# A change to a kernel

A Trainium2 kernel in Tile for eight cores. Each change is traced through the code before it is run; then its result is given, and at the end why.

## The inputs

From the reference program:

~~~python
kernel_name = 'mk_seq_preln_d1_jaxref_r8_227589'
~~~

The reference program's inputs, by name, type and shape, before any split over the cores:

~~~text
L0_attn_x: bfloat16 [8, 512, 128]
L0_attn_qkv_w: bfloat16 [384, 128]
L0_attn_qkv_b: bfloat16 [384]
L0_attn_proj_w: bfloat16 [128, 128]
L0_attn_proj_b: bfloat16 [128]
L0_ffn_Wqkv: bfloat16 [6, 128, 3072]
L0_ffn_q_scale: bfloat16 [6, 64]
L0_ffn_k_scale: bfloat16 [6, 64]
L0_ffn_Wo: bfloat16 [6, 1024, 128]
L0_ffn_ln_g: bfloat16 [6, 128]
L0_ffn_ln_b: bfloat16 [6, 128]
L0_ffn_W1: bfloat16 [6, 128, 682]
L0_ffn_b1: bfloat16 [6, 682]
L0_ffn_W2: bfloat16 [6, 341, 128]
L0_ffn_b2: bfloat16 [6, 128]
~~~

## The kernel

This version passes the check below.

~~~python
import numpy as np
import ml_dtypes
import concourse.bass as bass
import concourse.tile as tile
from concourse import mybir
from concourse.kernels.custom_comms.mesh import tile_mesh_allgather_device
BF = mybir.dt.bfloat16
F32 = mybir.dt.float32
ACTF = mybir.ActivationFunctionType
ALU = mybir.AluOpType
AX = mybir.AxisListType
NEG = -1.0e30
DEPTH = 6
DI = 341
SCORE_LIMIT = 300.0
SCORE_LIMIT0 = 500.0
LAG = 14
def input_shard_spec():
    return {"L0_attn_x": (("core_a", "core_b", "hbm"), None, None)}
def _const_pack():
    cols, off = [], {}
    def put(name, a):
        a = np.asarray(a, np.float64)
        assert a.shape[0] == 128
        off[name] = (sum(c.shape[1] for c in cols), a.shape[1])
        cols.append(a)
    I = np.eye(128)
    put("ident", I)
    R = np.zeros((128, 128))
    for h in range(16):
        for f in range(4):
            R[h * 8 + 4 + f, h * 8 + f] = -1.0
            R[h * 8 + f, h * 8 + 4 + f] = 1.0
    put("rot8", R)
    put("center", I - 1.0 / 128)
    put("mean", np.full((128, 128), 1.0 / 128))
    m = np.zeros((128, 128))
    for b in range(32):
        for a in range(64):
            ok = (b <= a) if a < 32 else (a - 32 <= b)
            if not ok:
                m[b, a] = m[b, 64 + a] = NEG
    put("lmask", m)
    w = np.zeros((128, 128))
    w[0, 0:32] = NEG
    put("w0mask", w)
    c = np.where(np.arange(128)[:, None] < np.arange(128)[None, :], NEG, 0.0)
    put("cmask", c)
    fr = 1.0 / 10000.0 ** (np.arange(4) / 4.0)
    ang = fr[np.arange(128) % 4][:, None] * np.arange(512)[None, :]
    put("cos8", np.cos(ang))
    put("sin8", np.sin(ang))
    j = (np.arange(128) // 8) % 4
    put("hsel", (j[:, None] == np.arange(4)[None, :]).astype(float))
    put("hblk", np.kron(np.eye(16), np.ones((8, 8))))
    o = np.zeros((128, 256))
    o[0] = 1.0
    put("row0", o)
    return np.concatenate(cols, 1).astype(ml_dtypes.bfloat16), off
def _rope_pack():
    half = np.arange(0, 64, 2, dtype=np.float64)
    inv = 1.0 / 10000.0 ** (half / 64)
    base = (half + 0.4 * 64) / (1.4 * 64)
    def block(pos, sgn):
        M = np.zeros((64, 64))
        s = base ** (sgn * pos / 16.0)
        c, sn = np.cos(pos * inv) * s, np.sin(pos * inv) * s
        i = np.arange(32)
        M[i, i] = c
        M[i + 32, i] = -sn
        M[i + 32, i + 32] = c
        M[i, i + 32] = sn
        B = np.zeros((128, 128))
        B[:64, :64] = M
        B[64:, 64:] = M
        return B
    q = np.stack([block(p, 1.0) for p in range(64)], 1)
    k = np.stack([block(p, -1.0) for p in range(-32, 64)], 1)
    return np.concatenate([q, k], 1).reshape(128, -1).astype(ml_dtypes.bfloat16)
def kernel(tc, ins, outs):
    nc = tc.nc
    PE, V, S, G, SP = nc.tensor, nc.vector, nc.scalar, nc.gpsimd, nc.sync
    from contextlib import ExitStack
    with ExitStack() as ctx:
        const = ctx.enter_context(tc.sbuf_pool(name="const", bufs=1))
        work = ctx.enter_context(tc.sbuf_pool(name="work", bufs=2))
        psA = ctx.enter_context(tc.psum_pool(name="psA", bufs=3))
        psB = ctx.enter_context(tc.psum_pool(name="psB", bufs=2))
        l0ctx = ExitStack()
        l0 = l0ctx.enter_context(tc.sbuf_pool(name="l0", bufs=1))
        S.preload_act_table_set("natural_log_exp_and_others")
        def load_x(pool):
            t = pool.tile([128, 4, 128], BF, name="x_sb")
            SP.dma_start(out=t[:], in_=ins["L0_attn_x"][0].rearrange("(t p) c -> p t c", p=128))
            return t
        def load_w0(pool):
            t = pool.tile([128, 3, 128], BF, name="qkvw")
            SP.dma_start(out=t[:], in_=ins["L0_attn_qkv_w"].rearrange("(s p) c -> p s c", p=128))
            u = pool.tile([128, 128], BF, name="pw")
            SP.dma_start(out=u[:], in_=ins["L0_attn_proj_w"][:, :])
            return t, u
        x_sb = load_x(l0)
        cnp, off = _const_pack()
        cdr = nc.inline_tensor(cnp, name="kconst")
        ct = const.tile([128, cnp.shape[1]], BF, name="ct")
        SP.dma_start(out=ct[:], in_=cdr[:, :])
        def C(name, a=None, b=None):
            o, n = off[name]
            a = 0 if a is None else a
            b = n if b is None else b
            return ct[:, o + a:o + b]
        qkvw, pw = load_w0(l0)
        bcol = const.tile([128, 4], BF, name="bcol")
        SP.dma_start(out=bcol[:, 0:3], in_=ins["L0_attn_qkv_b"].rearrange("(s p) -> p s", p=128))
        SP.dma_start(out=bcol[:, 3:4], in_=ins["L0_attn_proj_b"].rearrange("(p o) -> p o", o=1))
        qs = const.tile([128, 2, DEPTH], BF, name="qs")
        for hp in range(2):
            SP.dma_start(out=qs[64 * hp:64 * hp + 64, 0, :], in_=ins["L0_ffn_q_scale"].rearrange("l d -> d l"))
            SP.dma_start(out=qs[64 * hp:64 * hp + 64, 1, :], in_=ins["L0_ffn_k_scale"].rearrange("l d -> d l"))
        gb = const.tile([128, 3, DEPTH], BF, name="gb")
        for i, k in enumerate(("L0_ffn_ln_g", "L0_ffn_ln_b", "L0_ffn_b2")):
            SP.dma_start(out=gb[:, i, :], in_=ins[k].rearrange("l d -> d l"))
        mq = const.tile([128, 160, 128], BF, name="mq")
        rdr = nc.inline_tensor(_rope_pack(), name="krope")
        NW = 2
        wqkv = [const.tile([128, 3072], BF, name=f"wqkv{l}") for l in range(NW)] * 3
        wo = [const.tile([128, 8, 128], BF, name=f"wo{l}") for l in range(NW)] * 3
        w1 = [const.tile([128, 2, 384], BF, name=f"w1_{l}") for l in range(NW)] * 3
        w2 = [const.tile([128, 3, 128], BF, name=f"w2_{l}") for l in range(NW)] * 3
        b1r = [const.tile([128, 2, 384], BF, name=f"b1r{l}") for l in range(NW)] * 3
        for l in range(NW):
            G.memset(b1r[l][:], 0.0)
            G.memset(w1[l][:, :, DI:384], 0.0)
            G.memset(w2[l][:, 2, :], 0.0)
        rope_loaded = []
        def load_layer(l):
            SP.dma_start(out=wqkv[l][:], in_=ins["L0_ffn_Wqkv"][l])
            if l == 0 and not rope_loaded:
                rope_loaded.append(1)
                SP.dma_start(out=mq[:].rearrange("p a b -> p (a b)"), in_=rdr[:, :])
            SP.dma_start(out=wo[l][:], in_=ins["L0_ffn_Wo"][l].rearrange("(p k) n -> k p n", k=128))
            SP.dma_start(out=w1[l][:, :, 0:DI], in_=ins["L0_ffn_W1"][l].rearrange("k (s c) -> k s c", s=2))
            SP.dma_start(out=b1r[l][0:1, :, 0:DI], in_=ins["L0_ffn_b1"][l:l + 1].rearrange("o (s c) -> o s c", s=2))
            SP.dma_start(out=w2[l][:, 0:2, :], in_=ins["L0_ffn_W2"][l][0:256].rearrange("(c k) n -> k c n", k=128))
            SP.dma_start(out=w2[l][0:DI - 256, 2, :], in_=ins["L0_ffn_W2"][l][256:DI])
        load_layer(0)
        load_layer(1)
        eps = const.tile([128, 1], F32, name="eps")
        V.memset(eps[:], 1e-5)
        qsc = const.tile([128, 2, DEPTH], F32, name="qsc")
        sgn = const.tile([128, 2, DEPTH], F32, name="sgn")
        V.tensor_scalar(out=sgn[:], in0=qs[:], scalar1=0.0, scalar2=2.0, op0=ALU.is_ge, op1=ALU.mult)
        V.tensor_scalar(out=sgn[:], in0=sgn[:], scalar1=-1.0, scalar2=None, op0=ALU.add)
        V.tensor_tensor(out=qsc[:], in0=qs[:], in1=sgn[:], op=ALU.mult)
        V.tensor_scalar(out=qsc[:], in0=qsc[:], scalar1=1e-12, scalar2=None, op0=ALU.max)
        V.tensor_tensor(out=qsc[:], in0=qsc[:], in1=sgn[:], op=ALU.mult)
        iq2 = const.tile([128, 2, DEPTH], F32, name="iq2")
        V.tensor_tensor(out=iq2[:], in0=qsc[:], in1=qsc[:], op=ALU.mult)
        V.reciprocal(out=iq2[:], in_=iq2[:])
        sel = const.tile([128, 2, DEPTH, 2], BF, name="sel")
        V.memset(sel[:], 0.0)
        def fill_sel(w):
            for hp in range(2):
                V.tensor_copy(out=sel[64 * hp:64 * hp + 64, :, :, hp], in_=w[64 * hp:64 * hp + 64])
        ql = const.tile([DEPTH, 2, 64], BF, name="ql")
        SP.dma_start(out=ql[:, 0, :], in_=ins["L0_ffn_q_scale"][:, :])
        SP.dma_start(out=ql[:, 1, :], in_=ins["L0_ffn_k_scale"][:, :])
        qa = const.tile([DEPTH, 2, 64], F32, name="qa")
        V.scalar_tensor_tensor(out=qa[:], in0=ql[:], scalar=-1.0, in1=ql[:], op0=ALU.mult, op1=ALU.max)
        V.tensor_tensor(out=qa[:, :, 0:32], in0=qa[:, :, 0:32], in1=qa[:, :, 32:64], op=ALU.max)
        V.tensor_tensor(out=qa[:, 0, 0:32], in0=qa[:, 0, 0:32], in1=qa[:, 1, 0:32], op=ALU.mult)
        qb = const.tile([DEPTH, 1], F32, name="qb")
        V.tensor_reduce(out=qb[:], in_=qa[:, 0, 0:32], axis=AX.X, op=ALU.max)
        qd = const.tile([DEPTH, DEPTH], BF, name="qd")
        V.tensor_scalar(out=qd[:], in0=C("ident")[0:DEPTH, 0:DEPTH], scalar1=qb[:, 0:1], scalar2=8.25 * 128, op0=ALU.mult, op1=ALU.mult)
        fb = const.tile([128, 2, DEPTH], F32, name="fb")
        okl = const.tile([128, DEPTH], F32, name="okl")
        iqf = const.tile([128, 2, DEPTH], F32, name="iqf")
        def bounds():
            bps = psB.tile([128, 512], F32, tag="B")
            mm(bps[:, 0:DEPTH], C("mean")[0:DEPTH, :], qd[:])
            V.tensor_scalar(out=okl[:], in0=bps[:, 0:DEPTH], scalar1=SCORE_LIMIT, scalar2=None, op0=ALU.is_le)
            V.tensor_scalar(out=fb[:, 0], in0=bps[:, 0:DEPTH], scalar1=1.0 / 80, scalar2=1.0, op0=ALU.mult, op1=ALU.max)
            V.tensor_scalar(out=fb[:, 1], in0=okl[:], scalar1=-1.0, scalar2=1.0, op0=ALU.mult, op1=ALU.add)
            V.tensor_tensor(out=fb[:, 0], in0=fb[:, 0], in1=fb[:, 1], op=ALU.mult)
            V.tensor_tensor(out=fb[:, 0], in0=fb[:, 0], in1=okl[:], op=ALU.add)
            V.tensor_tensor(out=fb[:, 1], in0=fb[:, 0], in1=fb[:, 0], op=ALU.mult)
            V.tensor_copy(out=iqf[:, 1], in_=iq2[:, 1])
            V.tensor_tensor(out=iqf[:, 0], in0=iq2[:, 0], in1=fb[:, 1], op=ALU.mult)
            fill_sel(iqf)
        kn = [const.tile([128, 8, 544], BF, name=f"kn{i}") for i in range(2)]
        vn = [const.tile([128, 4, 16, 65], BF, name="vn")] * 2
        vs = [const.tile([128, 4, 16, 65], BF, name="vs")] * 2
        xsb = [const.tile([128, 513], BF, name=f"xsb{i}") for i in range(4)]
        for i in range(2):
            G.memset(kn[i][:, :, 0:32], 0.0)
        G.memset(vn[0][:, :, :, 64:65], 1.0)
        G.memset(vs[0][0:32, 0], 0.0)
        for i in range(4):
            G.memset(xsb[i][64:128, 0:1], 0.0)
        rall = const.tile([128, DEPTH, 2, 2, 2, 8], F32, name="rall")
        r0all = const.tile([128, 4, 16], F32, name="r0all")
        def mm(out, lhsT, rhs, start=True, stop=True):
            return PE.matmul(out, lhsT, rhs, start=start, stop=stop, skip_group_check=True)
        bR = const.tile([128, 2], F32, name="bR")
        hs32 = const.tile([128, 4], F32, name="hs32")
        x1 = const.tile([128, 512], F32, name="x1")
        x1b = const.tile([128, 512], BF, name="x1b")
        z = const.tile([128, 2, 512], F32, name="z")
        bv32 = const.tile([128, 1], F32, name="bv32")
        bp32 = const.tile([128, 1], F32, name="bp32")
        V.tensor_copy(out=bv32[:], in_=bcol[:, 2:3])
        V.tensor_copy(out=bp32[:], in_=bcol[:, 3:4])
        g32 = const.tile([128, 3, DEPTH], F32, name="g32")
        V.tensor_copy(out=g32[:], in_=gb[:])
        ok = const.tile([128, 8], F32, name="ok")
        def ln_stats(src, n, pool=work):
            xc = psB.tile([128, 512], F32, tag="B")
            mm(xc[:, 0:n], C("center"), src)
            sq = pool.tile([128, n], BF, tag="lnsq")
            S.activation(sq[:, 0:n], xc[:, 0:n], ACTF.Square)
            var = psB.tile([128, 512], F32, tag="B")
            mm(var[:, 0:n], C("mean"), sq[:, 0:n])
            lnv = pool.tile([128, n], F32, tag="lnv")
            S.activation(lnv[:, 0:n], var[:, 0:n], ACTF.Ln, bias=eps[:, 0:1])
            rstd = pool.tile([128, n], F32, tag="rstd")
            S.activation(rstd[:, 0:n], lnv[:, 0:n], ACTF.Exp, scale=-0.5)
            return xc, rstd
        def build(l0, x_sb, qkvw, pw, safe):
            def to_rows(st_src):
                st = l0.tile([128, 512], F32, tag="lnv")
                V.tensor_copy(out=st[:], in_=st_src)
                tp = psA.tile([128, 1024], F32, tag="A", name="tp")
                for n in range(4):
                    PE.transpose(tp[:, 128 * n:128 * n + 128], st[:, 128 * n:128 * n + 128], id32[:])
                return tp[:, 0:512].rearrange("p (n k) -> p n k", n=4)
            def exp_rows(dst, rows, m, scale):
                d = l0.tile([128, 512], F32, tag="lnv")
                V.tensor_tensor(out=d[:].rearrange("p (a k) -> p a k", k=m.shape[2]), in0=rows, in1=m, op=ALU.subtract)
                pt = l0.tile([128, 512], BF, tag="lnsq")
                S.activation(pt[:], d[:], ACTF.Exp, scale=scale)
                tb = psB.tile([128, 1024], BF, tag="B", name="tb")
                for n in range(4):
                    PE.transpose(tb[:, 128 * n:128 * n + 128], pt[:, 128 * n:128 * n + 128], C("ident"))
                V.tensor_copy(out=dst, in_=tb[:, 0:512])
            if safe:
                V.tensor_copy(out=hs32[:], in_=C("hsel"))
            else:
                wsq = l0.tile([128, 2, 128], BF, tag="t1", name="wsq")
                V.tensor_tensor(out=wsq[:], in0=qkvw[:, 0:2], in1=qkvw[:, 0:2], op=ALU.mult)
                wn = l0.tile([128, 6], F32, name="wn")
                V.tensor_reduce(out=wn[:, 0:1], in_=wsq[:].rearrange("p a b -> p (a b)"), axis=AX.X, op=ALU.add)
                V.tensor_tensor(out=wn[:, 1:3], in0=bcol[:, 0:2], in1=bcol[:, 0:2], op=ALU.mult)
                V.tensor_tensor(out=wn[:, 1:2], in0=wn[:, 1:2], in1=wn[:, 2:3], op=ALU.add)
                wb = l0.tile([128, 1], BF, name="wb")
                V.tensor_tensor(out=wb[:], in0=wn[:, 0:1], in1=wn[:, 1:2], op=ALU.add)
                hps = psB.tile([128, 512], F32, tag="B", name="hps")
                mm(hps[:, 0:1], C("hblk"), wb[:])
                V.tensor_scalar(out=wn[:, 3:4], in0=hps[:, 0:1], scalar1=130 * 0.5 / float(np.sqrt(8.0)), scalar2=None, op0=ALU.mult)
                V.tensor_scalar(out=ok[:, 0:1], in0=wn[:, 3:4], scalar1=SCORE_LIMIT0, scalar2=None, op0=ALU.is_le)
                V.tensor_scalar(out=wn[:, 4:5], in0=wn[:, 3:4], scalar1=1.0 / 80, scalar2=1.0, op0=ALU.mult, op1=ALU.max)
                V.reciprocal(out=wn[:, 4:5], in_=wn[:, 4:5])
                V.tensor_tensor(out=wn[:, 5:6], in0=ok[:, 0:1], in1=wn[:, 4:5], op=ALU.max)
                V.tensor_scalar(out=hs32[:], in0=C("hsel"), scalar1=wn[:, 5:6], scalar2=None, op0=ALU.mult)
            xT_ps = psB.tile([128, 1024], BF, tag="B")
            for t in range(4):
                PE.transpose(xT_ps[:, 128 * t:128 * t + 128], x_sb[:, t, :], C("ident"))
            xT = l0.tile([128, 512], BF, name="xT")
            V.tensor_copy(out=xT[:], in_=xT_ps[:, 0:512])
            wt_ps = psA.tile([128, 1024], F32, tag="A")
            for i, (src, rot) in enumerate(((0, "ident"), (1, "ident"), (2, "ident"), (0, "rot8"), (1, "rot8"))):
                mm(wt_ps[:, 128 * i:128 * i + 128], qkvw[:, src, :], C(rot))
            mm(wt_ps[:, 640:768], pw[:], C("ident"))
            mm(wt_ps[:, 768:770], C("rot8"), bcol[:, 0:2])
            wT = l0.tile([128, 768], BF, name="wT")
            S.activation(wT[:], wt_ps[:, 0:768], ACTF.Copy)
            V.tensor_copy(out=bR[:], in_=wt_ps[:, 768:770])
            xc, rstd = ln_stats(xT[:], 512, l0)
            xn = l0.tile([128, 512], BF, name="xn")
            V.tensor_tensor(out=xn[:], in0=xc[:], in1=rstd[:], op=ALU.mult)
            qk8 = []
            for i in range(2):
                ps = psA.tile([128, 1024], F32, tag="A")
                mm(ps[:, 0:512], wT[:, 128 * i:128 * i + 128], xn[:])
                mm(ps[:, 512:1024], wT[:, 384 + 128 * i:512 + 128 * i], xn[:])
                t1 = l0.tile([128, 512], BF, tag="t1")
                t2 = l0.tile([128, 512], BF, tag="t2")
                V.scalar_tensor_tensor(out=t1[:], in0=ps[:, 0:512], scalar=bcol[:, i:i + 1], in1=C("cos8"), op0=ALU.add, op1=ALU.mult)
                V.scalar_tensor_tensor(out=t2[:], in0=ps[:, 512:1024], scalar=bR[:, i:i + 1], in1=C("sin8"), op0=ALU.add, op1=ALU.mult)
                r = l0.tile([128, 512], BF, name=f"qk8_{i}")
                V.tensor_tensor(out=r[:], in0=t1[:], in1=t2[:], op=ALU.add)
                qk8.append(r)
            q8, k8 = qk8
            if safe:
                id32 = l0.tile([128, 128], F32, tag="t1", name="id32")
                V.tensor_copy(out=id32[:], in_=C("ident"))
            km = l0.tile([128, 4, 512], BF, name="km")
            for j in range(4):
                V.tensor_scalar(out=km[:, j, :], in0=k8[:], scalar1=hs32[:, j:j + 1], scalar2=None, op0=ALU.mult)
            v8 = l0.tile([128, 4, 16, 9], BF, name="v8")
            G.memset(v8[:, :, :, 8:9], 1.0)
            v_ps = psB.tile([128, 512], F32, tag="B")
            for t in range(4):
                mm(v_ps[:, 128 * t:128 * t + 128], xn[:, 128 * t:128 * t + 128], wT[:, 256:384])
            S.activation(v8[:, :, :, 0:8], v_ps[:].rearrange("p (t h d) -> p t h d", t=4, h=16), ACTF.Copy)
            def write_xs(dst, half, fn):
                T0 = 256 * half
                fn(slice(0, 64), dst[0:64, T0:T0 + 256])
                fn(slice(64, 128), dst[64:128, T0 + 1:T0 + 257])
            def attn0(half):
                T0 = 256 * half
                o_ps = psA.tile([128, 2, 512], F32, tag="A")
                for i in range(2):
                    mm(o_ps[:, i, 0:144], C("lmask")[64:128], C("cos8", 0, 144)[64:128])
                nk = 2 * half + 2
                mx8 = work.tile([128, 2, 16], F32, tag="mx8", name="mx8", bufs=1) if safe else None
                for pas, gp, kt in [(a, b, c) for a in range(2 if safe else 1) for b in range(2) for c in range(nk)]:
                        diag2 = kt == nk - 1
                        diag1 = kt == nk - 2
                        w = 128 if diag2 else 256
                        per = 512 // w
                        for j0 in range(0, 4, per):
                            s = psA.tile([128, 1024], F32, tag="A")
                            for gg in range(2):
                                g = 2 * gp + gg
                                for jj in range(per):
                                    o = 512 * gg + jj * w
                                    mm(s[:, o:o + w], km[32 * g:32 * g + 32, j0 + jj, 128 * kt:128 * kt + 128],
                                       q8[32 * g:32 * g + 32, T0 + 256 - w:T0 + 256], stop=not (diag1 or diag2))
                                    if diag1 or diag2:
                                        mm(s[:, o:o + 128], C("cmask"), C("ident"), start=False)
                            blocks = [(gg, jj, qt) for gg in range(2) for jj in range(per) for qt in range(2)
                                      if not (diag2 and qt == 0)]
                            if safe and pas == 0:
                                mb = work.tile([128, 8], F32, tag="mb", bufs=1)
                                for gg in range(2):
                                    V.tensor_reduce(out=mb[:, 4 * gg:4 * gg + 4], in_=to_rows(s[:, 512 * gg:512 * gg + 512]), axis=AX.X, op=ALU.max)
                                for n, (gg, jj, qt) in enumerate(blocks):
                                    h = 4 * (2 * gp + gg) + j0 + jj
                                    m, v = mx8[:, qt, h:h + 1], mb[:, n:n + 1]
                                    if kt == 0:
                                        V.tensor_copy(out=m, in_=v)
                                    else:
                                        V.tensor_tensor(out=m, in0=m, in1=v, op=ALU.max)
                                continue
                            p = work.tile([128, 1024], BF, tag="p", bufs=2)
                            if safe:
                                mb = work.tile([128, 8], F32, tag="mb", bufs=1)
                                for n, (gg, jj, qt) in enumerate(blocks):
                                    h = 4 * (2 * gp + gg) + j0 + jj
                                    V.tensor_copy(out=mb[:, n:n + 1], in_=mx8[:, qt, h:h + 1])
                                for gg in range(2):
                                    exp_rows(p[:, 512 * gg:512 * gg + 512], to_rows(s[:, 512 * gg:512 * gg + 512]),
                                             mb[:, 4 * gg:4 * gg + 4].unsqueeze(2).broadcast_to([128, 4, 128]), float(1.0 / np.sqrt(8.0)))
                            else:
                                S.activation(p[:], s[:], ACTF.Exp, scale=float(1.0 / np.sqrt(8.0)))
                            for gg in range(2):
                                for jj in range(per):
                                    h = 4 * (2 * gp + gg) + j0 + jj
                                    for qt in range(2):
                                        if diag2 and qt == 0:
                                            continue
                                        o = 512 * gg + jj * w + (0 if diag2 else 128 * qt)
                                        mm(o_ps[:, qt, 9 * h:9 * h + 9], p[:, o:o + 128], v8[:, kt, h, :], start=False)
                on = work.tile([128, 2, 128], BF, tag="on8")
                rr = r0all[:, 2 * half:2 * half + 2, :]
                ov = o_ps[:, :, 0:144].rearrange("p q (h d) -> p q h d", h=16)
                V.reciprocal(out=rr, in_=ov[:, :, :, 8])
                for qt in range(2):
                    V.tensor_tensor(out=on[:, qt].rearrange("p (h d) -> p h d", h=16), in0=ov[:, qt, :, 0:8],
                                    in1=rr[:, qt].unsqueeze(2).broadcast_to([128, 16, 8]), op=ALU.mult)
                ot_ps = psB.tile([128, 1024], BF, tag="B")
                for qt in range(2):
                    PE.transpose(ot_ps[:, 128 * qt:128 * qt + 128], on[:, qt, :], C("ident"))
                ot = work.tile([128, 256], BF, tag="ot8")
                V.tensor_scalar(out=ot[:], in0=ot_ps[:, 0:256], scalar1=bv32[:, 0:1], scalar2=None, op0=ALU.add)
                y = psB.tile([128, 512], F32, tag="B")
                mm(y[:, 0:256], wT[:, 640:768], ot[:])
                tt = slice(T0, T0 + 256)
                V.scalar_tensor_tensor(out=x1[:, tt], in0=y[:, 0:256], scalar=bp32[:, 0:1], in1=xT[:, tt], op0=ALU.add, op1=ALU.add)
                V.tensor_copy(out=x1b[:, tt], in_=x1[:, tt])
                xc, rstd = ln_stats(x1b[:, tt], 256)
                write_xs(xsb[0], half, lambda sl, d: V.tensor_tensor(out=d, in0=xc[sl, 0:256], in1=rstd[sl, 0:256], op=ALU.mult))
                V.tensor_tensor(out=z[:, 0, tt], in0=xc[:, 0:256], in1=rstd[:, 0:256], op=ALU.mult)
            def layer_attn(l, half):
                T0 = 256 * half
                xs = xsb[(2 * l) % 4]
                xin = xs[:, T0:T0 + 256]
                K, VN, VS = kn[l % 2], vn[l % 2], vs[l % 2]
                a = 2 * half
                raw = [work.tile([128, 8, 256], BF, tag=f"raw{i}", name=f"raw{i}") for i in range(2)]
                ssp = psB.tile([128, 512], F32, tag="B")
                n = 0
                for i in (1, 0):
                    for c in range(2):
                        ps = psA.tile([128, 1024], F32, tag="A")
                        for p in range(4):
                            o = 1024 * i + 128 * (4 * c + p)
                            mm(ps[:, 256 * p:256 * p + 256], wqkv[l][:, o:o + 128], xin)
                        r = raw[i][:, 4 * c:4 * c + 4, :].rearrange("p a b -> p (a b)")
                        S.activation(r, ps[:], ACTF.Copy, scale=qsc[:, i, l:l + 1])
                        sq = work.tile([128, 4, 256], BF, tag="sq", bufs=2)
                        eng = G if n == 1 else V
                        n += 1
                        eng.tensor_tensor(out=sq[:].rearrange("p a b -> p (a b)"), in0=r, in1=r, op=ALU.mult)
                        for t in range(2):
                            for p in range(4):
                                o = 32 * t + 16 * i + 2 * (4 * c + p)
                                mm(ssp[:, o:o + 2], sq[:, p, 128 * t:128 * t + 128], sel[:, i, l, :])
                        yield
                ssc = work.tile([128, 64], F32, tag="ssc")
                V.tensor_scalar(out=ssc[:], in0=ssp[:, 0:64], scalar1=1e-24, scalar2=None, op0=ALU.max)
                lns = work.tile([128, 64], F32, tag="lns")
                S.activation(lns[:], ssc[:], ACTF.Ln)
                r = work.tile([128, 2, 2, 16], BF, tag="r")
                S.activation(r[:].rearrange("p a b c -> p (a b c)"), lns[:], ACTF.Exp, scale=-0.5)
                yield
                for t in range(2):
                    ps = psA.tile([128, 1024], F32, tag="A")
                    for c in range(2):
                        mm(ps[:, 512 * c:512 * c + 512], xs[:, T0 + 128 * t:T0 + 128 * t + 128], wqkv[l][:, 2048 + 512 * c:2560 + 512 * c])
                    S.activation(VN[:, 2 * half + t, :, 0:64], ps[:].rearrange("p (h d) -> p h d", h=16), ACTF.Copy)
                    yield
                SP.dma_start(out=VS[32:128, a:a + 2], in_=VN[0:96, a:a + 2])
                if half == 0:
                    SP.dma_start(out=VS[0:32, 1], in_=VN[96:128, 0])
                else:
                    SP.dma_start(out=VS[0:32, 2:4], in_=VN[96:128, 1:3])
                qn = work.tile([128, 8, 256], BF, tag="qn", bufs=1)
                dst = [qn[:], K[:, :, 32 + T0:32 + T0 + 256]]
                qh = work.tile([128, 8, 4, 64], BF, tag="qh")
                kh = work.tile([128, 8, 4, 96], BF, tag="kh", bufs=1)
                for i, (src, n, out) in ((1, (K, 3, kh)), (0, (qn, 2, qh))):
                    rb = psA.tile([128, 8, 256], BF, tag="A")
                    for t in range(2):
                        for h in range(16):
                            PE.transpose(rb[64 * (h % 2):64 * (h % 2) + 64, h // 2, 128 * t:128 * t + 128],
                                         r[:, t, i, h:h + 1].broadcast_to([128, 64]), C("ident"))
                    V.tensor_tensor(out=dst[i], in0=raw[i][:], in1=rb[:], op=ALU.mult)
                    yield
                    for c in range(n):
                        ps = psA.tile([128, 32, 8, 4], F32, tag="A")
                        for b in range(32):
                            pos = 32 * c + b
                            if i == 0:
                                rhs = src[:].rearrange("p a (f b) -> p a f b", f=4)[:, :, :, pos]
                            else:
                                rhs = src[:, :, T0 + pos:T0 + pos + 193:64]
                            mm(ps[:, b], mq[:, 64 * i + pos, :], rhs)
                        o = out[:, :, :, 32 * c:32 * c + 32].rearrange("p a f b -> p b a f")
                        if c % 2 == 0:
                            V.tensor_copy(out=o, in_=ps[:])
                        else:
                            S.activation(o, ps[:], ACTF.Copy)
                        yield
                on = [work.tile([128, 8, 2, 64], BF, tag=f"on{e}", name=f"on{e}", bufs=1) for e in range(2)]
                for c in range(2):
                    s = psA.tile([128, 2, 4, 4, 32], F32, tag="A")
                    for hp in range(2):
                        mm(s[:, hp].rearrange("p a b c -> p (a b) c"), C("lmask"),
                           C("ident", 0, 32).unsqueeze(1).broadcast_to([128, 16, 32]), stop=False)
                        if half == 0:
                            mm(s[:, hp, :, 0, :], C("w0mask"), C("row0", 0, 128).rearrange("p (a b) -> p a b", a=4), start=False, stop=False)
                    for pr in range(4):
                        for t in range(2):
                            for kd in range(2):
                                for e in range(2):
                                    for hp in range(2):
                                        rows = slice(64 * hp, 64 * hp + 64)
                                        f = 2 * t + e
                                        mm(s[64 * e:64 * e + 64, hp, pr, 2 * t + kd, :],
                                           kh[rows, 4 * c + pr, f, 32 * kd:32 * kd + 64],
                                           qh[rows, 4 * c + pr, f, 32 * kd:32 * kd + 32], start=False)
                    p = work.tile([128, 2, 4, 4, 32], BF, tag="p", bufs=2)
                    if safe:
                        for hp in range(2):
                            rows = to_rows(s[:, hp].rearrange("p a b c -> p (a b c)"))
                            mb = work.tile([128, 8], F32, tag="mb", bufs=1)
                            V.tensor_reduce(out=mb[:].rearrange("p (a e) -> p a e", a=4), in_=rows.rearrange("p a (e k) -> p a e k", e=2), axis=AX.X, op=ALU.max)
                            exp_rows(p[:, hp].rearrange("p a b c -> p (a b c)"), rows.rearrange("p a (e k) -> p (a e) k", e=2),
                                     mb[:].unsqueeze(2).broadcast_to([128, 8, 64]), 8.0)
                    else:
                        S.activation(p[:].rearrange("p a b c d -> p (a b c d)"), s[:].rearrange("p a b c d -> p (a b c d)"), ACTF.Exp, scale=8.0)
                    yield
                    for e in range(2):
                        o_ps = psA.tile([128, 2, 512], F32, tag="A")
                        for hp in range(2):
                            for pr in range(4):
                                for t in range(2):
                                    for kd in range(2):
                                        vv = VN if kd else VS
                                        mm(o_ps[64 * t + 32 * kd:64 * t + 32 * kd + 32, hp, 65 * pr:65 * pr + 65],
                                           p[64 * e:64 * e + 64, hp, pr, 2 * t + kd, :],
                                           vv[64 * e:64 * e + 64, a + t, 2 * (4 * c + pr) + hp, :])
                        ov = o_ps[:, :, 0:260].rearrange("p a (h d) -> p a h d", h=4)
                        rr = rall[:, l, half, c, e].rearrange("p (a h) -> p a h", a=2)
                        V.reciprocal(out=rr, in_=ov[:, :, :, 64])
                        V.tensor_tensor(out=on[e][:, 4 * c:4 * c + 4].rearrange("p h a d -> p a h d"), in0=ov[:, :, :, 0:64],
                                        in1=rr.unsqueeze(3).broadcast_to([128, 2, 4, 64]), op=ALU.mult)
                        yield
                otp = psA.tile([128, 8, 2, 2, 64], BF, tag="A")
                for e in range(2):
                    for p in range(8):
                        PE.transpose(otp[:, p, :, e, :], on[e][:, p].rearrange("p a b -> p (a b)"), C("ident"))
                ot = work.tile([128, 8, 256], BF, tag="ot", bufs=1)
                V.tensor_copy(out=ot[:].rearrange("p a b -> p (a b)"), in_=otp[:].rearrange("p a b c d -> p (a b c d)"))
                yield
                y = psB.tile([128, 512], F32, tag="B")
                for p in range(8):
                    mm(y[:, 0:256], wo[l][:, p, :], ot[:, p, :], start=p == 0, stop=p == 7)
                zi, zo = z[:, 0, T0:T0 + 256], z[:, 1, T0:T0 + 256]
                xo = xsb[(2 * l + 1) % 4]
                write_xs(xo, half, lambda sl, d: V.tensor_tensor(out=d, in0=y[sl, 0:256], in1=z[sl, 0, T0:T0 + 256], op=ALU.add))
                V.tensor_tensor(out=zo, in0=y[:, 0:256], in1=zi, op=ALU.add)
                yield
            def layer_ffn(l, half):
                T0 = 256 * half
                xs = xsb[(2 * l + 1) % 4]
                xc, rstd = ln_stats(xs[:, T0:T0 + 256], 256)
                yield
                xn1 = work.tile([128, 256], BF, tag="xn1")
                V.tensor_tensor(out=xn1[:], in0=xc[:, 0:256], in1=rstd[:, 0:256], op=ALU.mult)
                xn2 = work.tile([128, 256], BF, tag="xn2")
                V.tensor_scalar(out=xn2[:], in0=xn1[:], scalar1=g32[:, 0, l:l + 1], scalar2=g32[:, 1, l:l + 1], op0=ALU.mult, op1=ALU.add)
                hg = []
                for s in (1, 0):
                    ps = psA.tile([128, 1024], F32, tag="A")
                    for c in range(3):
                        mm(ps[:, 256 * c:256 * c + 256], b1r[l][:, s, 128 * c:128 * c + 128], C("row0"), stop=False)
                        mm(ps[:, 256 * c:256 * c + 256], w1[l][:, s, 128 * c:128 * c + 128], xn2[:], start=False)
                    hg.append(ps)
                    if s == 1:
                        ge = work.tile([128, 768], BF, tag="ge")
                        gi = S.activation(ge[:], ps[:, 0:768], ACTF.Gelu)
                        with tc.high_priority():
                            pl = S.preload_act_table_set("natural_log_exp_and_others")
                        tc.add_manual_dep(pl.ins, gi.ins.name, mybir.DependencyInfo(mybir.DependencyClass.NoSync, mybir.DependencyReason.DATA), reason="table order")
                    yield
                hh = work.tile([128, 768], BF, tag="hh")
                V.tensor_tensor(out=hh[:], in0=hg[1][:, 0:768], in1=ge[:], op=ALU.mult)
                yield
                y = psB.tile([128, 512], F32, tag="B")
                for c in range(3):
                    mm(y[:, 0:256], w2[l][:, c, :], hh[:, 256 * c:256 * c + 256], start=c == 0, stop=c == 2)
                zi = z[:, 1, T0:T0 + 256]
                b2 = g32[:, 2, l:l + 1]
                if l < DEPTH - 1:
                    write_xs(xsb[(2 * l + 2) % 4], half,
                             lambda sl, d: V.scalar_tensor_tensor(out=d, in0=y[sl, 0:256], scalar=b2[sl], in1=z[sl, 1, T0:T0 + 256], op0=ALU.add, op1=ALU.add))
                    V.scalar_tensor_tensor(out=z[:, 0, T0:T0 + 256], in0=y[:, 0:256], scalar=b2, in1=zi, op0=ALU.add, op1=ALU.add)
                else:
                    zx = work.tile([128, 256], F32, tag="zx")
                    V.tensor_tensor(out=zx[:], in0=zi, in1=x1[:, T0:T0 + 256], op=ALU.add)
                    V.scalar_tensor_tensor(out=fin[:, T0:T0 + 256], in0=y[:, 0:256], scalar=b2, in1=zx[:], op0=ALU.add, op1=ALU.add)
                    ft = psB.tile([128, 1024], BF, tag="B")
                    for t in range(2):
                        PE.transpose(ft[:, 128 * t:128 * t + 128], fin[:, T0 + t:T0 + 256:2], C("ident"))
                    V.tensor_copy(out=mine[:, 2 * half:2 * half + 2, :].rearrange("p a b -> p (a b)"), in_=ft[:, 0:256])
                yield
            def stream(half):
                for l in range(DEPTH):
                    if half == 1 and l >= 1 and l + 1 < DEPTH:
                        load_layer(l + 1)
                    yield from layer_attn(l, half)
                    if l == DEPTH - 1 and half == 1 and not safe:
                        check_ok()
                    yield from layer_ffn(l, half)
            return attn0, stream
        def check_ok():
            mr = work.tile([128, 4], F32, tag="mr")
            ra = rall[:].rearrange("p a b c d e -> p (a b c d e)")
            V.tensor_reduce(out=mr[:, 0:1], in_=ra, axis=AX.X, op=ALU.max)
            V.tensor_reduce(out=mr[:, 1:2], in_=ra, axis=AX.X, op=ALU.min)
            r0 = r0all[:].rearrange("p a b -> p (a b)")
            V.tensor_reduce(out=mr[:, 2:3], in_=r0, axis=AX.X, op=ALU.max)
            V.tensor_reduce(out=mr[:, 3:4], in_=r0, axis=AX.X, op=ALU.min)
            V.tensor_scalar(out=ok[:, 1:3], in0=mr[:, 0:4:2], scalar1=1e36, scalar2=None, op0=ALU.is_le)
            V.tensor_scalar(out=ok[:, 3:5], in0=mr[:, 1:4:2], scalar1=2e-38, scalar2=None, op0=ALU.is_ge)
            V.tensor_reduce(out=ok[:, 5:6], in_=okl[:], axis=AX.X, op=ALU.min)
            okm = work.tile([128, 1], F32, tag="okm")
            V.tensor_reduce(out=okm[:], in_=ok[:, 0:6], axis=AX.X, op=ALU.min)
            bad = work.tile([128, 1], BF, tag="bad")
            V.tensor_scalar(out=bad[:], in0=okm[:], scalar1=1.0, scalar2=None, op0=ALU.is_lt)
            fps = psB.tile([128, 512], F32, tag="B", name="fps")
            mm(fps[0:1, 0:1], bad[:], C("mean", 0, 1))
            V.tensor_scalar(out=flag[:], in0=fps[0:1, 0:1], scalar1=0.0, scalar2=None, op0=ALU.is_gt)
        def interleave(a, b, lag=LAG):
            for _ in range(lag):
                next(a)
            live = [a, b]
            while live:
                for st in list(live):
                    try:
                        next(st)
                    except StopIteration:
                        live.remove(st)
        flag = const.tile([1, 1], mybir.dt.int32, name="flag")
        fin = const.tile([128, 512], BF, name="fin")
        mine = const.tile([128, 4, 128], BF, name="mine")
        attn0, stream = build(l0, x_sb, qkvw, pw, False)
        bounds()
        attn0(0)
        lead = stream(0)
        for _ in range(LAG):
            next(lead)
        attn0(1)
        l0ctx.close()
        interleave(lead, stream(1), 0)
        redo = nc.values_load(flag[0:1, 0:1], min_val=0, max_val=1)
        with tc.If(redo > 0):
            with tc.sbuf_pool(name="l0s", bufs=1) as l0s:
                x_sb = load_x(l0s)
                qkvw, pw = load_w0(l0s)
                load_layer(0)
                load_layer(1)
                fill_sel(iq2)
                attn0, stream = build(l0s, x_sb, qkvw, pw, True)
                for half in range(2):
                    attn0(half)
                interleave(stream(0), stream(1))
        late = ctx.enter_context(tc.sbuf_pool(name="late", bufs=1))
        every = late.tile([128, 8, 512], BF, name="every")
        tile_mesh_allgather_device(tc, every[:], mine[:].rearrange("p a b -> p (a b)"), "R p f -> S p R f", replica_groups=[list(range(8))])
        for r in range(8):
            SP.dma_start(out=outs[0][r].rearrange("(h p t) c -> p h (t c)", h=2, p=128),
                         in_=every[:, r, :].rearrange("p (h x) -> p h x", h=2))
~~~

## The check

Each version is built for the chip and then run in the instruction-level simulator with its race detector on. The run must end, and the outputs must be finite and agree with the reference within bounds. A version can fail by a data race, a semaphore race, a deadlock, NaN or inf, wrong values, a read of memory that it has not written, or a refusal by the build. The simulator fills memory that was never written with NaN and refuses most reads of bytes that still belong to an earlier tile. Tile gives a tile its slot at its first write; tiles of one tag take their slots in the order in which the code first writes them, while other ready work may be reordered; a deadlock over slots is found when the kernel is built.

## Change 1, to the kernel above

~~~diff
--- before.py
+++ after.py
@@ -39,7 +39,7 @@
         for a in range(64):
             ok = (b <= a) if a < 32 else (a - 32 <= b)
             if not ok:
-                m[b, a] = m[b, 64 + a] = NEG
+                m[b::32, a] = m[b::32, 64 + a] = NEG
     put("lmask", m)
     w = np.zeros((128, 128))
     w[0, 0:32] = NEG
@@ -311,7 +311,7 @@
                 T0 = 256 * half
                 o_ps = psA.tile([128, 2, 512], F32, tag="A")
                 for i in range(2):
-                    mm(o_ps[:, i, 0:144], C("lmask")[64:128], C("cos8", 0, 144)[64:128])
+                    mm(o_ps[:, i, 0:144], C("w0mask")[64:128], C("cos8", 0, 144)[64:128])
                 nk = 2 * half + 2
                 mx8 = work.tile([128, 2, 16], F32, tag="mx8", name="mx8", bufs=1) if safe else None
                 for pas, gp, kt in [(a, b, c) for a in range(2 if safe else 1) for b in range(2) for c in range(nk)]:
@@ -456,9 +456,11 @@
                 on = [work.tile([128, 8, 2, 64], BF, tag=f"on{e}", name=f"on{e}", bufs=1) for e in range(2)]
                 for c in range(2):
                     s = psA.tile([128, 2, 4, 4, 32], F32, tag="A")
+                    for g in range(4):
+                        rows = slice(32 * g, 32 * g + 32)
+                        mm(s[:, g // 2, 2 * (g % 2):2 * (g % 2) + 2].rearrange("p a b c -> p (a b) c"), C("lmask")[rows],
+                           C("ident", 32 * g, 32 * g + 32)[rows].unsqueeze(1).broadcast_to([32, 8, 32]), stop=False)
                     for hp in range(2):
-                        mm(s[:, hp].rearrange("p a b c -> p (a b) c"), C("lmask"),
-                           C("ident", 0, 32).unsqueeze(1).broadcast_to([128, 16, 32]), stop=False)
                         if half == 0:
                             mm(s[:, hp, :, 0, :], C("w0mask"), C("row0", 0, 128).rearrange("p (a b) -> p a b", a=4), start=False, stop=False)
                     for pr in range(4):
@@ -482,22 +484,23 @@
                     else:
                         S.activation(p[:].rearrange("p a b c d -> p (a b c d)"), s[:].rearrange("p a b c d -> p (a b c d)"), ACTF.Exp, scale=8.0)
                     yield
-                    for e in range(2):
-                        o_ps = psA.tile([128, 2, 512], F32, tag="A")
-                        for hp in range(2):
-                            for pr in range(4):
+                    o_ps = [psA.tile([128, 2, 512], F32, tag="A", name=f"o{e}") for e in range(2)]
+                    for hp in range(2):
+                        for pr in range(4):
+                            for kd in range(2):
+                                vv = VN if kd else VS
                                 for t in range(2):
-                                    for kd in range(2):
-                                        vv = VN if kd else VS
-                                        mm(o_ps[64 * t + 32 * kd:64 * t + 32 * kd + 32, hp, 65 * pr:65 * pr + 65],
+                                    for e in range(2):
+                                        mm(o_ps[e][64 * t + 32 * kd:64 * t + 32 * kd + 32, hp, 65 * pr:65 * pr + 65],
                                            p[64 * e:64 * e + 64, hp, pr, 2 * t + kd, :],
                                            vv[64 * e:64 * e + 64, a + t, 2 * (4 * c + pr) + hp, :])
-                        ov = o_ps[:, :, 0:260].rearrange("p a (h d) -> p a h d", h=4)
+                    for e in range(2):
+                        ov = o_ps[e][:, :, 0:260].rearrange("p a (h d) -> p a h d", h=4)
                         rr = rall[:, l, half, c, e].rearrange("p (a h) -> p a h", a=2)
                         V.reciprocal(out=rr, in_=ov[:, :, :, 64])
                         V.tensor_tensor(out=on[e][:, 4 * c:4 * c + 4].rearrange("p h a d -> p a h d"), in0=ov[:, :, :, 0:64],
                                         in1=rr.unsqueeze(3).broadcast_to([128, 2, 4, 64]), op=ALU.mult)
-                        yield
+                    yield
                 otp = psA.tile([128, 8, 2, 2, 64], BF, tag="A")
                 for e in range(2):
                     for p in range(8):
~~~

### Trace

1. Hunks, in order.
 - `_const_pack`: `m[b::32, a]` replicates the local mask into rows b, b+32, b+64, b+96 of `lmask`.
 - `attn0`: the zero-fill of `o_ps` (tag A, two banks) takes `w0mask` rows 64:128 as its weights instead of `lmask`.
 - `layer_attn` mask: two K=128 matmuls, one per bank of `s`, become four K=32 matmuls at rows 32g, each writing half a bank.
 - `layer_attn` PV: both `o_ps` tiles (tag A) are requested together, the loops run hp, pr, kd, t, e, and the two yields become one per c.

2. Constant pack. For b=0, a=40, the test `a - 32 <= b` is 8 <= 0, which is false. Rows 0, 32, 64 and 96 therefore get NEG at columns 40 and 104. The loop ends at b=31, whose slice gives rows 31, 63, 95 and 127. The shape remains 128 x 128, so offsets are unchanged. All 128 rows now carry the mask.

3. Does `attn0` still start from zero? `w0mask` has NEG only in `w[0, 0:32]`, so rows 64:128 are zero. The other operand is `cos8` columns 0:144, which is finite. The product is zero over columns 0:144 of each bank. Both slices start at partition 64, and each bank receives one start. The old `lmask` rows would no longer be zero, so this edit is needed and it closes.

4. Values and shapes of the new mask matmuls. For g=0 the weights are `lmask[0:32]` and the moving operand is ident[0:32, 0:32] broadcast to [32, 8, 32], which is 256 columns. Output element (a, j, n) is `lmask[n, a]`, as before. For g=3, rows 96:128 with ident columns 96:128 give the same values. Both operands start at partition 32g, which is a legal row tile. Taken singly, each product is right.

5. Banks of these writes. `s` is [128, 2, 4, 4, 32] in F32, so one hp is 4*4*32 = 512 words, exactly one bank. The destinations are:
 - g=0: hp 0, pr 0:2, columns 0:256 of the first bank;
 - g=1: hp 0, pr 2:4, columns 256:512 of the same bank;
 - g=2 and g=3: the same two halves of the second bank.

6. Does the second start in a bank harm the first half? `mm` has `start=True` by default, and the new call passes only `stop=False`. All four are therefore group starts. The Trainium skill, page "PSUM — Partial Sum Buffer", says a first matmul clears the written-bits over the whole 2 KiB bank in the quadrants it writes, whichever bytes it covers, and leaves the data.
 - After g=0: bits set on 0:256.
 - After g=1, whose output spans all 128 partitions: bits clear on 0:256, set on 256:512.
 - g=2 and g=3 do the same to bank 1.
 The mask data for pr 0 and 1 remains, but its bits are gone.

7. Follow a later write, half 1, hp=0, pr=0, t=0, kd=0, e=0. The line `mm(s[64 * e:64 * e + 64, hp, pr, 2 * t + kd, :], ..., start=False)` hits columns 0:32 with bits clear, so it overwrites the mask with the bare score. The middle write pr=1, t=1, kd=0 covers columns 192:224 and also overwrites. The last, pr=3, t=1, kd=1, covers columns 480:512, where bits are set, and adds correctly. Half the heads lose the causal and lookback mask.

8. Half 0 adds `w0mask` to window column 0 of each pr with `start=False`. For pr 0 and 1 this overwrites there, setting the bits; the score then adds to it. Keys 0:32 of window 0 stay masked, but the triangular part is lost. Columns 32:128 of those pr behave as in step 7. No line reseeds the mask before `S.activation(..., ACTF.Exp, scale=8.0)`.

9. Would the loss be finite? The scores of unmasked entries are bounded through `SCORE_LIMIT` and `fb`, and those of the entries let in are likely small enough too. Keys that should be excluded enter numerator and denominator alike, through the ones column of `vn`. The result is an ordinary weighted mean over too many keys. `check_ok` looks at reciprocals and bounds, which stay plausible; even a redo would call the same `layer_attn` with the same mask lines.

10. Do g=0 and g=1 also collide? They use row tiles 0 and 32 and write one bank and the same quadrants. The tensor-engine page of the Trainium skill says row tiles may overlap in the array, and the PSUM page says different row tiles may not write a bank at the same time. Tile supplies only queue order between two TensorE instructions. This is a second real fault on hardware; whether the race detector flags two writes on one engine is not shown by any line.

11. PV loops. Row tile 64e writes its own `o_ps[e]`, so the two row tiles lie in different tiles and banks. The column tiles 64t+32kd are distinct quadrants of one bank for one e. Each (quadrant, pr) region is a single start-and-stop product, so a later start clears only bits that nothing accumulates on. Normalisation reads after all writes.

12. Slots and yields. Tag A has three slots. `s` is released after the Exp, and two `o_ps` tiles take two, with the next `s` in the third. Later tiles wait on releases by the vector reads, which depend on earlier matmuls. No cycle appears. Two fewer yields per `layer_attn` shift the interleave; `next(lead)` 14 times still falls inside the first layers, before exhaustion.

13. Forecast. The cleared bits of step 6 occur on every schedule and drop the mask for pr 0 and 1 in every layer, giving finite wrong values. The row-tile collision of step 10 is the rival, and would come earlier if the detector reports it. Wrong values are expected.

Verdict before the run: it gives wrong values (chance of passing: 5 in 100).

### Result

The version failed with a data race.

~~~text
concourse.bass_interp.WorkerRaceCondition: Worker process crashed during simulation: 1 (exit code 1), 2 (exit code 1), 3 (exit code 1), 4 (exit code 1), 5 (exit code 1), 6 (exit code 1), 7 (exit code 1), 8 (exit code 1)
Worker 1 raised bass_rust.PsumBankConflict: PSUM bank conflict (core 0): PE WRITE(s_1075) and the earlier PE WRITE(s_1075) both use PSUM bank 0, partitions 0-31, and nothing orders them: the earlier instruction is PE instruction #1242 and engine PE is only synchronized with PE instructions through #1176. PSUM collision: two Tensor Engine matmuls from different row tiles (stationary operands at SBUF partitions 0 and 32, tiling mode 32x128) write the same PSUM bank quadrant (partitions 0-127 and 0-127) without ordering. The PE array runs different row tiles of one tiling mode concurrently; on tr [cut]
Prior Instruction I-1076 :  PE Matmult out=[dt.float32@s_1075_set:[[1024, 128], [1, 256]]] in=[dt.bfloat16@ct_112_set:[[2308, 32], [0, 8], [1, 32]], dt.bfloat16@ct_112_set+512:[[2308, 32], [1, 128]]] start_tensor_calc=True stop_tensor_calc=False tile_size=(32, 128) tile_position=(0, 0) ldweights=False  layer=timed_kernel
Current Instruction I-1077 :  PE Matmult out=[dt.float32@s_1075_set+256:[[1024, 128], [1, 256]]] in=[dt.bfloat16@ct_112_set+73888:[[2308, 32], [0, 8], [1, 32]], dt.bfloat16@ct_112_set+74368:[[2308, 32], [1, 128]]] start_tensor_calc=True stop_tensor_calc=False tile_size=(32, 128) tile_position=(32, 0) ldweights=False  layer=timed_kernel
Prior Instruction Traceback:
File "kernel.py", line 611, in kernel
interleave(lead, stream(1), 0)
File "kernel.py", line 597, in interleave
next(st)
File "kernel.py", line 567, in stream
yield from layer_attn(l, half)
File "kernel.py", line 461, in l
~~~

## Trying a fix

Step 10 found it: I-1076 (g=0, row tile 0) and I-1077 (g=1, row tile 32) both write `s_1075` in bank 0, with nothing ordering them. Step 6's bit clearing shares the origin. One K=32 product per bank supplies a single row tile and a single start.

~~~diff
--- before.py
+++ after.py
@@ -457,8 +457,8 @@
                 for c in range(2):
                     s = psA.tile([128, 2, 4, 4, 32], F32, tag="A")
-                    for g in range(4):
-                        rows = slice(32 * g, 32 * g + 32)
-                        mm(s[:, g // 2, 2 * (g % 2):2 * (g % 2) + 2].rearrange("p a b c -> p (a b) c"), C("lmask")[rows],
-                           C("ident", 32 * g, 32 * g + 32)[rows].unsqueeze(1).broadcast_to([32, 8, 32]), stop=False)
+                    for hp in range(2):
+                        rows = slice(64 * hp, 64 * hp + 32)
+                        mm(s[:, hp].rearrange("p a b c -> p (a b) c"), C("lmask")[rows],
+                           C("ident", 64 * hp, 64 * hp + 32)[rows].unsqueeze(1).broadcast_to([32, 16, 32]), stop=False)
                     for hp in range(2):
                         if half == 0:
~~~

Bank hp now gets 16*32 = 512 mask columns from row tile 64*hp, where its scores' row tile also starts, so one start sets every bit before the adds. The replicated mask, K=32 products and paired PV loops stay. The remaining risks are the change from 32-row to 64-row mode within a bank, and the two `o_ps` tiles held together; `attn0` already mixes 32-row and 128-row modes, and 25 yields per layer still suit a lag of 14. Chance of passing: 88 in 100.

The patched version passed the check.

The run confirms that with one mask product per bank the race report is gone and the outputs agree; it was not run on a chip. This cures the fault, and the single start also covers step 6, which no run tested alone. The patch gives up half of the split: two row tiles carry the mask instead of four, and the `lmask` copies at partitions 32 to 63 and 96 to 127 go unread. The paired PV loops stay.

## Why change 1 failed

The rule that decides is that of the Trainium skill, page "PSUM — Partial Sum Buffer": software must keep different row tiles of one tiling mode off one bank and quadrant at the same time, disjoint columns included. That page measured error 1004 for it at four or more columns, so a chip would be harmed. Before the change, one K=128 product filled each bank of `s`, so the mask brought neither a second row tile nor a second start to a bank.

The trace in hindsight. Step 10 found the pair, then set it aside: "whether the race detector flags two writes on one engine is not shown by any line". The check runs a race detector and lists a data race among the failures, and step 10 had already stated that two row tiles may not write one bank at the same time and that Tile adds only queue order between them. That was enough to rank it first: the collision is met when the two matmuls run, before any output is compared. Step 13 put the wrong values ahead, though it allowed that the collision "would come earlier if the detector reports it".

The cleared bits of steps 5 to 8 are a second fault by the PSUM page, not shown by a run because the simulation stopped first.

Step 12's "two `o_ps` tiles take two, with the next `s` in the third" was loose, since tag A tiles of the other stream compete for the same slots; the patched version keeps that pairing, and its run met no deadlock.

To carry over. When one matmul is replaced by products of smaller K at different start partitions, check that no two of those row tiles of one tiling mode write the same PSUM bank and quadrant without a wait or an explicit drain, disjoint columns included. Check also that no later start covers the bank and quadrant of columns that are still to be added to.
